# Perceiver block with long-context cross-attention, causal linear self-attention and routed MLPs

A Trainium2 kernel in raw Bass, and a series of changes to it. Each change is traced through the code, then its result is given.

The sync engine streams context tiles, key blocks and weight chunks; the tensor engine projects each tile to keys and values, forms scores and attends, while the scalar, vector and GpSimd engines apply sigmoids, normalise keys and split operands into high and low parts. Normalised keys pass through DRAM: `put_keys` writes `k_dram`, `get_keys` reads it back into `k_rows`, and `split_keys` forms `kt_hi` and `kt_lo`. Attention sums gather in `o_sum` by units, tile 0 alone and then three tiles each, after which `cross` applies `wp`, `piece` applies `qkv_w`, and linear self-attention and the MLP layers follow. Every engine runs its own stream in program order, and counting semaphores such as `k_blocked`, `k_moved`, `kt_lo_made` and `s_made` order one stream against another.

## The inputs

The reference program's inputs, by name, type and shape:

~~~text
x: float32 [1, 256, 512]
ctx_1024: float32 [1, 25088, 512]
L0_xattn_Wq: float32 [512, 512]
L0_xattn_Wk: float32 [512, 512]
L0_xattn_Wv: float32 [512, 512]
L0_xattn_gq: float32 [32]
L0_xattn_bq: float32 [32]
L0_xattn_gk: float32 [32]
L0_xattn_bk: float32 [32]
L0_xattn_Wp: float32 [512, 512]
L0_xattn_bp: float32 [512]
L0_attn_qkv_w: float32 [512, 1536]
L0_attn_qkv_b: float32 [1536]
L0_attn_out_w: float32 [512, 512]
L0_attn_out_b: float32 [512]
L0_ffn_ln_g: float32 [512]
L0_ffn_ln_b: float32 [512]
L0_ffn_router_w: float32 [512, 8]
L0_ffn_up_W: float32 [8, 512, 2048]
L0_ffn_up_b: float32 [8, 2048]
L0_ffn_down_W: float32 [8, 2048, 512]
L0_ffn_down_b: float32 [8, 512]
L0_ffn_spec0_W: float32 [2, 2048, 2048]
L0_ffn_spec0_b: float32 [2, 2048]
L0_ffn_ln0_g: float32 [2, 2048]
L0_ffn_ln0_b: float32 [2, 2048]
L0_ffn_spec1a_W: float32 [2, 2048, 1024]
L0_ffn_spec1a_b: float32 [2, 1024]
L0_ffn_spec1b_W: float32 [2, 1024, 2048]
L0_ffn_spec1b_b: float32 [2, 2048]
L0_ffn_ln1_g: float32 [2, 2048]
L0_ffn_ln1_b: float32 [2, 2048]
L0_ffn_spec2_W: float32 [2, 2048, 2048]
L0_ffn_spec2_b: float32 [2, 2048]
~~~

## The kernel

This version passes the check below. Parts that the changes do not touch are left out, as marked.

~~~python
from contextlib import ExitStack
import concourse.bass as bass
from concourse import mybir
TOK, C, H, D = 256, 512, 16, 32
NK = 25088
P = 128
TT, CT = TOK // P, C // P
KT = NK // P
HG = P // D
DR = D - 1
CR = H * DR
NG = H // HG
F, E, HALVES = 2048, 8, 2
FT = F // P
UNIT = 3
Q, K, V = 0, 1, 2
CHUNK = 2048
WR = 4
RAW = 2
LAYERS = [
    ("up0", "gelu", 4, "xn", "h1", 0),
    ("up1", "gelu", 4, "xn", "h2", 1),
# ... lines 23 to 33 left out
OUT_TILES = {"up0": 16, "up1": 16, "up2": 16, "up3": 16, "spec0": 16, "spec1a": 8, "spec1b": 16,
             "spec2": 16, "down0": 0, "down1": 0, "down2": 0, "down3": 0}
DOWNS = [name for name, kind, *_ in LAYERS if kind == "down"]
NORMS = ["spec0", "spec1b"]
NORM_OUT = {"spec0": "h2", "spec1b": "h1"}
APPLY_IN = {"spec1b": "spec0", "down2": "spec1b"}
LAST_READER = {"up0": ("down1", 1), "up1": ("down3", 1), "spec1a": ("spec0", 0), "norm spec0": ("spec1a", 0),
               "up2": ("spec1b", 0), "spec2": ("down0", 0), "norm spec1b": ("spec2", 0), "up3": ("down2", 0)}
STEPS = {
# ... lines 43 to 47 left out
SPREAD = 1.0 / (D - D ** 0.5)
def layer_chunks(name, kt):
    return (E // HALVES) if name.startswith("down") else OUT_TILES[name] * kt * P // CHUNK
ROOT_STEPS = 4
ROOT_OPS = 3 + 3 * ROOT_STEPS
CHUNKS = {n: layer_chunks(n, kt) for n, _, kt, *_ in LAYERS}
CHUNKS_HALF = sum(CHUNKS.values())
TILES_HALF = sum(OUT_TILES.values())
EARLY = {n: max(0, OUT_TILES[n] - CHUNKS[n]) for n in CHUNKS}
EARLY_HALF = sum(EARLY.values())
CHUNK_BASE, FILL_BASE, EARLY_BASE, STAGE_BASE = {}, {}, {}, {}
# ... lines 59 to 66 left out
SOURCE = {"spec0": "up0", "spec1a": "up1", "spec1b": "spec1a", "spec2": "up2",
          "down0": "spec0", "down1": "spec1b", "down2": "spec2", "down3": "up3"}
COLS, BIAS_COLS = {}, 0
# ... lines 70 to 73 left out
BIAS = {"up0": ("up_b", 0), "up1": ("up_b", 1), "up2": ("up_b", 2), "up3": ("up_b", 3),
        "spec0": ("spec0_b", 0), "spec1a": ("spec1a_b", 0), "spec1b": ("spec1b_b", 0),
        "spec2": ("spec2_b", 0)}
def perceiver_block(nc, a, out, NKT=KT):
    f32, f32r = mybir.dt.float32, mybir.dt.float32r
    ALU, ACT, AX = mybir.AluOpType, mybir.ActivationFunctionType, mybir.AxisListType.X
    last_unit = (NKT - 1) // UNIT
    life = ExitStack()
    with life:
        def sb(name, shape, dt=f32, scope=life):
            return scope.enter_context(nc.sbuf_tensor(name, shape, dt))
        def ps(name, shape, scope):
            return scope.enter_context(nc.psum_tensor(name, shape, f32))
        def sem(name):
            return life.enter_context(nc.semaphore(name))
        named = {}
        def once(name):
            if name not in named:
                named[name] = sem(name)
            return named[name]
# ... lines 94 to 203 left out
        def as_rows(t):
            return t.rearrange("p a b -> p (a b)").rearrange("p (t c) -> p t c", t=TT)
# ... lines 206 to 209 left out
        k_dram = [nc.dram_tensor(f"k_dram{i}", (P, HG, C // HG), f32).ap() for i in range(2)]
# ... lines 211 to 237 left out
        def wait(eng, s, v):
            if not isinstance(v, int) or v > 0:
                eng.wait_ge(s, v)
        def times(it, per, more):
            return per * it + more if isinstance(it, int) else it * per + more
        def tile_of(it, r, more=0):
            return times(it, 2 * UNIT, r + more)
        def unit_of(it, u, more=0):
            return times(it, 2, u + more)
        def runs_of(it, u, more=0):
            return times(it, 8, 4 * u - 2 + more)
        def moved(it, r, per=1):
            return times(it, 48 * per, 16 * per * (r // 2 + 1))
        def at(half, per_half, q, per_q, more):
            v = half * per_half + more
            return v if isinstance(q, int) and q == 0 else v + q * per_q
        def one(t, i):
            return t[:, i] if isinstance(i, int) else t[:, bass.ds(i, 1)].rearrange("p o t -> p (o t)")
        def per_row(ap2, n):
            return ap2.unsqueeze(2).to_broadcast([ap2.shape[0], ap2.shape[1], n])
        def repeat(ap2, n):
            return ap2.unsqueeze(1).to_broadcast([ap2.shape[0], n, ap2.shape[1]])
        def quads(eng, name, kt):
            n = layer_chunks(name, kt) // 4
            if n <= 2:
                yield from range(n)
            else:
                with eng.Fori(0, n) as q:
                    yield q
        def spread_tiles(name, q, i):
            if name not in APPLY_IN:
                return ()
            per = FT // CHUNKS[name]
            return range(per * (4 * q + i), per * (4 * q + i + 1))
        def hook(name, q, i):
            return STEPS.get((name, 4 * q + i), (None, None)) if isinstance(q, int) else (None, None)
        def vector_high(name, n):
            return n % 2 == 1 if name in NORMS else name.startswith("up") and n % 4 == 3
        def y_count(half, name):
            return 2 + 2 * (half * len(DOWNS) + DOWNS.index(name))
        block = life.enter_context(nc.Block())
        @block.sync
        def _(sp):
            for name, dst in (("x", x), ("wq", wq), ("wk", wk), ("wv", wv), ("head_vecs", head_vecs)):
                sp.dma_start(dst[:], a[name]).then_inc(once(name + "_in"), 16)
            def load_ctx(it, r):
                wait(sp, ctx_lo_made, tile_of(it, r, -2))
                t = tile_of(it, r)
                tile = a["ctx"][t] if isinstance(t, int) else \
                    a["ctx"][bass.ds(t, 1)].rearrange("o p n -> (o p) n")
                sp.dma_start(raw[r % 3][:].rearrange("p a b -> p (a b)"), tile).then_inc(raw_in[r % 3], 16)
            for r in range(3):
                load_ctx(0, r)
            sp.dma_start(w_raw[0][:], a["w"][0]).then_inc(w_in[0], 16)
            for name, dst in (("bias_rows", rows), ("out_w", out_w), ("ln_rows", lnv),
                              ("router_w", router_w), ("down_b", down_b), ("bias_cols", vec)):
                sp.dma_start(dst[:], a[name]).then_inc(once(name + "_in"), 16)
            def put_keys(it, r):
                sp.wait_ge(k_blocked, tile_of(it, r, 1))
                for b in range(HG):
                    sp.dma_start(k_dram[r % 2][:, b].rearrange("(q d) n -> d q n", q=HG),
                                 k_blocks[r % 2][b * D:(b + 1) * D]).then_inc(k_put[r % 2], 16)
            def get_keys(it, r):
                sp.wait_ge(k_put[r % 2], moved(it, r, HG))
                sp.dma_start(k_rows[r % 2][:], k_dram[r % 2])\
                    .then_inc(k_moved[r % 2], 16)
            def step(it, r, more=True):
                put_keys(it, r)
                if more:
                    load_ctx(it, r + 3)
                get_keys(it, r)
            def weight_part(n):
                name, dst, c, cols = ("wp", wp, n, slice(0, C)) if n < CT else \
                    ("qkv_w", qkv_w, n % CT, slice((n // CT - 1) * C, n // CT * C))
                sp.dma_start(dst[:, c, cols], a[name][:, c, cols]).then_inc(once(name + "_in"), 16)
            for r in range(18):
                step(0, r)
                if r == 2:
                    sp.wait_ge(once("q_parts_made"), 1)
                if r >= 2:
                    weight_part(r - 2)
            with sp.Fori(3, NKT // 6) as it:
                for r in range(6):
                    step(it, r)
            for r in range(NKT // 6 * 6, NKT):
                step(0, r, more=(r + 3 < NKT))
            sp.wait_ge(attended_high, last_unit + 1)
            sp.dma_start(w_raw[1][:], a["w"][1]).then_inc(w_in[1], 16)
            with sp.Fori(1, HALVES * CHUNKS_HALF // RAW) as it:
                for i in range(RAW):
                    sp.wait_ge(w_lo_made, it * RAW + (i - RAW + 1))
                    sp.dma_start(w_raw[i][:], a["w"][bass.ds(it * RAW + i, 1)]
                                 .rearrange("o p n -> (o p) n")).then_inc(w_in[i], 16)
            for i in range(TT):
                sp.wait_ge(y_read, 2 + TT * HALVES * len(DOWNS) - TT + i + 1)
                sp.dma_start(out[:, i], x[:, i]).then_inc(done, 16)
            sp.wait_ge(done, 16 * TT)
        @block.gpsimd
        def _(pool):
            g = nc.gpsimd
            own, count = sem("pool_own"), [0]
            def link(ins):
                count[0] += 1
                ins.then_inc(own, 1)
                pool.wait_ge(own, count[0])
            def deviations(n, tag):
                pool.wait_ge(once(tag + "_var"), 1)
                g.tensor_tensor(stat[:, 2, 0:n], stat[:, 3, 0:n], neg_half[:].to_broadcast([P, n]),
                                ALU.pow).then_inc(once(tag + "_dev"), 1)
# ... lines 347 to 363 left out
            def low_part(it, r):
                pool.wait_ge(ctx_hi_made, tile_of(it, r, 1))
                wait(pool, v_made, tile_of(it, r, -1))
                g.tensor_tensor(ctx_lo[r % 2][:], raw[r % 3][:], ctx_hi[r % 2][:].bitcast(f32),
                                ALU.subtract).then_inc(ctx_lo_made, 1)
            def deviation(it, r):
                pool.wait_ge(k_sum_made, tile_of(it, r, 1))
# ... lines 371 to 374 left out
                g.tensor_tensor(k_var[:, 2], k_var[:, 1], neg_half[:].to_broadcast([P, H]), ALU.pow)\
                    .then_inc(k_dev_made, 1)
            def step(it, r, last=False):
                if not last:
                    low_part(it, r + 1)
                deviation(it, r)
# ... lines 381 to 393 left out
            g.tensor_tensor(x[:], x[:], repeat(rows[:, 0], TT), ALU.add).then_inc(once("x_offset"), 1)
            pool.wait_ge(summed_low, last_unit + 1)
            pool.wait_ge(summed_high, last_unit + 1)
            link(g.memset(causal[:], 1.0))
            link(g.affine_select(out=causal[:], in_=causal[:], compare_op=ALU.is_ge, fill=0.0, base=0,
                                 pattern=[[1, P]], channel_multiplier=-1))
            g.memset(ones[:], 1.0).then_inc(once("mid_consts"), 1)
            def half_deviations(tag, first, n):
                for i in range(TT):
                    pool.wait_ge(once(tag + "_var"), i + 1)
                    cols = slice(first + n * i, first + n * (i + 1))
                    g.tensor_tensor(stat[:, 2, cols], stat[:, 3, cols], neg_half[:].to_broadcast([P, n]),
                                    ALU.pow).then_inc(once(tag + "_dev"), 1)
# ... lines 407 to 417 left out
        def _(act):
            s = nc.scalar
            def sigmoid(it, u, run):
                act.wait_ge(s_made, runs_of(it, u, run + 1))
                if run == 0:
                    wait(act, attended_first, unit_of(it, u))
                else:
                    wait(act, attended_high, unit_of(it, u))
                s.activation(probs[run][:], s_ps[:], ACT.Sigmoid).then_inc(probs_made, 1)
            def square(it, r):
# ... lines 428 to 434 left out
            def unit(it, u):
                sigmoid(it, u, 0)
                sigmoid(it, u, 1)
                square(it, UNIT * u + 1)
                sigmoid(it, u, 2)
                square(it, UNIT * u + 2)
                sigmoid(it, u, 3)
                square(it, UNIT * u + 3)
# ... lines 443 to 452 left out
            for run in range(4):
                sigmoid(0, last_unit, run)
            act.wait_ge(attended_high, last_unit + 1)
            def high(half, q, base, i):
                act.wait_ge(w_in[i % RAW], at(half, 8 * CHUNKS_HALF, q, 32, 8 * base + 16 * (i // 2 + 1)))
                act.wait_ge(w_used, at(half, CHUNKS_HALF, q, 4, base + i + 1))
                s.activation(w_hi[i][:], w_raw[i % RAW][:], ACT.Copy).then_inc(w_hi_made, 1)
# ... lines 460 to 466 left out
            def exponential(i, which):
                act.wait_ge(once("qk_min_made"), 2 * i + (1 if which == K else 2))
                part = qk_min[:, i, which * C:(which + 1) * C]
                s.activation(part, part, ACT.Exp).then_inc(once("qk_exp"), 1)
            def copy_turned(i, which):
                act.wait_ge(once("qk_turned"), 2 * i + (1 if which == K else 2))
                s.activation(qk_t[:, which, :, i * P:(i + 1) * P],
                             mid_ps[:, turned_bank[i, which]].rearrange("p (g t) -> p g t", g=NG),
                             ACT.Copy).then_inc(once("qk_t_made"), 1)
# ... lines 476 to 499 left out
            def column(key, half, q, per_q, more):
                first, per = COLS[key]
                i = at(half, per, q, per_q, first + more)
                return vec[:, i:i + 1] if isinstance(i, int) else vec[:, bass.ds(i, 1)]
            def wait_free(half, writer):
                reader, back = LAST_READER[writer]
                if half >= back:
                    act.wait_ge(w_used, (half - back) * CHUNKS_HALF + CHUNK_BASE[reader] + CHUNKS[reader] + 4)
# ... lines 508 to 567 left out
        def _(dve):
            v = nc.vector
            own, count = sem("dve_own"), [0]
            def link(ins):
                count[0] += 1
                ins.then_inc(own, 1)
                dve.wait_ge(own, count[0])
                return ins
            def low(half, q, base, i):
                dve.wait_ge(w_hi_made, at(half, CHUNKS_HALF, q, 4, base + i + 1))
                v.tensor_tensor(w_lo[i][:], w_raw[i % RAW][:], w_hi[i][:].bitcast(f32), ALU.subtract)\
                    .then_inc(w_lo_made, 1)
            def row_stats(src, tag):
                for i in range(TT):
                    link(v.bn_stats(row_stat[:, i], src[:, i]))
                    link(v.bn_aggr(row_mean[:, i], row_stat[:, i]))
                v.tensor_scalar(stat[:, 3, 0:TT], row_mean[:, :, 1], 1e-5, None, ALU.add)\
                    .then_inc(once(tag + "_var"), 1)
                dve.wait_ge(once(tag + "_dev"), 1)
            def layernorm_rows(dst, src, tag):
                row_stats(src, tag)
                for i in range(TT):
                    v.tensor_scalar(dst[:, i], src[:, i], row_mean[:, i, 0:1], stat[:, 2, i:i + 1],
                                    ALU.subtract, ALU.mult).then_inc(once(tag + "n_made"), 1)
            def layernorm(dst, src, cen, sqr, eps, tag, meanwhile):
                n, w = dst.shape[1], dst.shape[2]
                link(v.tensor_reduce(stat[:, 1, 0:n], src, AX, ALU.add))
# ... lines 595 to 604 left out
            def high_part(it, r):
                if isinstance(it, int) and 2 * UNIT * it + r >= NKT:
                    return
                dve.wait_ge(raw_in[r % 3], times(it, 32, 16 * (r // 3 + 1)))
                wait(dve, v_made, tile_of(it, r, -1))
                v.tensor_copy(ctx_hi[r % 2][:], raw[r % 3][:]).then_inc(ctx_hi_made, 1)
            def split_keys(it, r):
                dve.wait_ge(k_moved[r % 2], moved(it, r))
                if not isinstance(it, int) or r >= UNIT:
                    u, place = (r - 1) // UNIT, (r - 1) % UNIT
                    dve.wait_ge(s_made, runs_of(it, u, place + 2))
                hi, lo = (k[r % 3][:].rearrange("p g (b k) -> p b g k", b=HG) for k in (kt_hi, kt_lo))
                rows_ = k_rows[r % 2][:].rearrange("p b (g k) -> p b g k", g=NG)
                v.tensor_copy(hi, rows_).then_inc(kt_hi_made, 1)
                dve.wait_ge(kt_hi_made, tile_of(it, r, 1))
                v.tensor_tensor(lo, rows_, hi.bitcast(f32), ALU.subtract).then_inc(kt_lo_made, 1)
            def copy_values(it, r):
                dve.wait_ge(v_made, tile_of(it, r, 1))
                if not isinstance(it, int) or r >= 2 * UNIT:
                    dve.wait_ge(attended_high, unit_of(it, (r - 1) // UNIT, 0))
                v.tensor_copy(v_sb[r % 6][:], kv_ps[:, 1]).then_inc(v_copied, 1)
            def sum_squares(it, r):
                dve.wait_ge(k_sq_made, tile_of(it, r, 1))
                v.tensor_reduce(k_var[:, 0], k_sq[:], AX, ALU.add).then_inc(k_sum_made, 1)
            def normalise(it, r):
                dve.wait_ge(k_kept, tile_of(it, r, 1))
                dve.wait_ge(k_dev_made, tile_of(it, r, 1))
                wait(dve, k_blocked, tile_of(it, r))
                v.tensor_tensor(k_n[:, :, 0:DR], k_c[:], per_row(k_var[:, 2], DR), ALU.mult)\
                    .then_inc(k_normed, 1)
                dve.wait_ge(k_normed, tile_of(it, r, 1))
                wait(dve, kt_lo_made, tile_of(it, r, -1))
                v.transpose(k_blocks[r % 2][:].rearrange("p q (g k) -> p q g k", g=NG),
                            k_n[:].rearrange("p (g q) d -> p q g d", g=NG)).then_inc(k_blocked, 1)
            def sum_outputs(it, u, first=False):
                for half, attended, summed in ((0, attended_low, summed_low), (1, attended_high, summed_high)):
                    part = slice(2 * half, 2 * half + 2)
                    dve.wait_ge(attended, unit_of(it, u, 1))
                    if first:
                        v.tensor_copy(o_sum[:, part], o_ps[:, part]).then_inc(summed, 1)
                    else:
                        dve.wait_ge(summed, unit_of(it, u))
                        v.tensor_tensor(o_sum[:, part], o_sum[:, part], o_ps[:, part], ALU.add).then_inc(summed, 1)
            def step(it, r, split=True):
                high_part(it, r + 1)
                sum_squares(it, r)
                copy_values(it, r)
                normalise(it, r)
                if split:
                    split_keys(it, r - 1)
            def unit(it, u, first=False):
                sum_outputs(it, u - 1, first)
                split_keys(it, UNIT * u)
                step(it, UNIT * u + 1, split=False)
                step(it, UNIT * u + 2)
                step(it, UNIT * u + 3)
            dve.wait_ge(once("consts"), 1)
            dve.wait_ge(once("x_in"), 16)
            layernorm_rows(xn, x, "x")
            dve.wait_ge(once("wv_in"), 16)
            link(v.tensor_copy(wv_hi[:], wv[:]))
            v.tensor_tensor(wv_lo[:], wv[:], wv_hi[:].bitcast(f32), ALU.subtract)\
                .then_inc(once("wv_split"), 1)
            dve.wait_ge(once("xn_turned"), TT)
            v.tensor_copy(x_t[:], x_turned_in).then_inc(once("x_t_made"), 1)
            dve.wait_ge(once("wk_centred"), 1)
            for c in range(CT):
                wk_ps = s_ps[:, c].rearrange("p j t -> p (j t)")[:, 0:CR]
                link(v.tensor_copy(wk_hi[:, c], wk_ps))
                link(v.tensor_tensor(wk_lo[:, c], wk_ps, wk_hi[:, c].bitcast(f32), ALU.subtract))
            dve.sem_inc(once("wk_split"), 1)
            high_part(0, 0)
# ... lines 677 to 698 left out
            v.tensor_tensor(q_lo[:], q_turned_in, q_hi[:].bitcast(f32), ALU.subtract)\
                .then_inc(once("q_parts_made"), 1)
            normalise(0, 0)
            copy_values(0, 0)
# ... lines 703 to 722 left out
            for i in range(TT):
                dve.wait_ge(once("x1_dev"), i + 1)
                v.tensor_scalar(xn[:, i], x[:, i], row_mean[:, i, 0:1], stat[:, 2, i:i + 1],
                                ALU.subtract, ALU.mult).then_inc(once("x1n_made"), 1)
            for i in range(TT):
                dve.wait_ge(once("x1n_turned"), i + 1)
# ... lines 729 to 731 left out
            def with_bias(i, which, n):
                dve.wait_ge(once("piece_made"), n)
                return v.tensor_tensor(qkv[:, i, which * C:(which + 1) * C], mid_ps[:, piece_bank[i, which]],
                                       rows[:, 2 + which], ALU.add)
# ... lines 736 to 744 left out
            def normalise_queries(i):
# ... lines 746 to 748 left out
                link(v.tensor_reduce(norm[:, i], by_head[0], AX, ALU.add))
                link(v.tensor_scalar(norm[:, i], norm[:, i], 1e-6, None, ALU.add))
                link(v.reciprocal(norm[:, i], norm[:, i]))
                v.tensor_tensor(by_head[1], by_head[1], per_row(norm[:, i], D), ALU.mult)\
# ... lines 753 to 760 left out
                if i == 0:
                    low(0, 0, 0, 1)
            with_bias(1, V, 6).then_inc(once("values_made"), 1)
            dve.wait_ge(once("mid_consts"), 1)
            dve.wait_ge(once("first_scores"), 1)
            for h in range(HG):
                v.tensor_tensor(first_scores[:, h], mid_ps[:, old_bank[h]].rearrange("p (g t) -> p g t", g=NG),
                                repeat(causal[:], NG), ALU.mult).then_inc(once("first_masked"), 1)
            dve.wait_ge(once("new_scores"), 1)
            for h in range(HG):
                v.tensor_tensor(later_scores[:, h], mid_ps[:, new_bank[h]].rearrange("p (g t) -> p g t", g=NG),
                                repeat(causal[:], NG), ALU.mult).then_inc(once("later_masked"), 1)
            dve.wait_ge(once("x1_offset"), 1)
            dve.wait_ge(once("ln_rows_in"), 16)
            for i in range(TT):
                dve.wait_ge(once("self_made"), i + 1)
                link(v.tensor_tensor(x[:, i], x[:, i], mid_ps[:, self_bank[i]], ALU.add))
                dve.sem_inc(once("x2_made"), 1)
                link(v.bn_stats(row_stat[:, i], x[:, i]))
                link(v.bn_aggr(row_mean[:, i], row_stat[:, i]))
                v.tensor_scalar(stat[:, 3, 4 + 2 * i:5 + 2 * i], row_mean[:, i, 1:2], 1.0 + 1e-5, 1e-10,
                                ALU.mult, ALU.add)
                v.tensor_scalar(stat[:, 3, 5 + 2 * i:6 + 2 * i], row_mean[:, i, 1:2], 1e-5, None, ALU.add)\
                    .then_inc(once("x2_var"), 1)
                link(v.scalar_tensor_tensor(nx[:, i], x[:, i], row_mean[:, i, 0:1], lnv[:, 0],
                                            ALU.subtract, ALU.mult))
                dve.wait_ge(once("x2_dev"), i + 1)
                v.scalar_tensor_tensor(nx[:, i], nx[:, i], stat[:, 2, 4 + 2 * i:5 + 2 * i], lnv[:, 1],
                                       ALU.mult, ALU.add).then_inc(once("nx_made"), 1)
                if i == 0:
                    low(0, 0, 0, 2)
            turned = [y_ps[:, i].rearrange("p (c t) -> p c t", c=CT) for i in range(TT)]
            xn_hi, xn_lo = hid["xn"]
            for i in range(TT):
                rows_ = slice(i * P, (i + 1) * P)
                dve.wait_ge(once("nx_turned"), i + 1)
                link(v.tensor_copy(xn_hi[:, :, rows_], turned[i]))
                v.tensor_tensor(xn_lo[:, :, rows_], turned[i], xn_hi[:, :, rows_].bitcast(f32),
                                ALU.subtract).then_inc(once("xn_split"), 1)
            for i in range(TT):
                v.tensor_copy(nx_t[:, :, i * P:(i + 1) * P], turned[i]).then_inc(once("nx_t_made"), 1)
            for i in range(TT):
                v.tensor_scalar(xn[:, i], x[:, i], row_mean[:, i, 0:1], stat[:, 2, 5 + 2 * i:6 + 2 * i],
                                ALU.subtract, ALU.mult).then_inc(once("xn_rows_made"), 1)
            dve.wait_ge(once("xn_rows_made"), TT)
            v.tensor_tensor(x[:], x[:], xn[:], ALU.add).then_inc(once("x_with_rows"), 1)
            low(0, 0, 0, 3)
            dve.sem_inc(h_made, 4)
            def router_logits():
                dve.wait_ge(once("logits"), 1)
                lg = m_ps[:, 0, 0:TT * E].rearrange("p (t e) -> p t e", t=TT)
                link(v.tensor_reduce(rt[:, 2, :, 0], lg, AX, ALU.max))
                v.tensor_tensor(rt[:, 0], lg, per_row(rt[:, 2, :, 0], E), ALU.subtract)\
                    .then_inc(once("logits_less_max"), 1)
            def router_gates():
# ... lines 816 to 832 left out
                v.tensor_tensor(rt[:, 5], rt[:, 5], per_row(rt[:, 2, :, 1], E), ALU.mult)\
                    .then_inc(once("gates"), 1)
            def low_tile(half, q, per_q, name, dst, n):
                dve.wait_ge(f_read, at(half, TILES_HALF, q, per_q, FILL_BASE[name] + n + 1 + 4))
                hi, lo = (one(t, q * per_q + n) for t in hid[dst])
                if vector_high(name, n):
                    link(v.tensor_copy(hi, stage[n % 4][:]))
                v.tensor_tensor(lo, stage[n % 4][:], hi.bitcast(f32), ALU.subtract).then_inc(h_made, 1)
            def low_applied(half, norm, n):
                dve.wait_ge(applied, half * (2 * FT) + FT * NORMS.index(norm) + n + 1)
                hi, lo = (t[:, n] for t in hid[NORM_OUT[norm]])
                if vector_high(norm, n):
                    link(v.tensor_copy(hi, stage[n % 4][:]))
                v.tensor_tensor(lo, stage[n % 4][:], hi.bitcast(f32), ALU.subtract).then_inc(h_made, 1)
            def normalisation(half, step, norm):
                k0 = NORMS.index(norm) if norm else 0
                var, root, scratch = moment[:, 1], moment[:, 2], moment[:, 3]
# ... lines 850 to 868 left out
                    def follow(ins):
                        done_before[0] += 1
                        ins.then_inc(root_step, 1)
                        dve.wait_ge(root_step, done_before[0])
# ... lines 873 to 887 left out
            def clear_sum():
                v.memset(pre_sum[:], 0.0).then_inc(pre_added, 1)
            def add_to_sum(half, q, per_q, name, e, n):
                dve.wait_ge(f_read, at(half, TILES_HALF, q, per_q, FILL_BASE[name] + n + 1 + 4))
                dve.wait_ge(pre_added, at(half, 2 * (FT + 1), q, per_q, (FT + 1) * e + n + 1))
                v.tensor_tensor(pre_sum[:], pre_sum[:], one(pre, q * per_q + n), ALU.add)\
                    .then_inc(pre_added, 1)
# ... lines 895 to 903 left out
            def router_step(name, q, i):
# ... lines 905 to 907 left out
                if (name, q, i) == ("spec1b", 1, 0):
                    dve.wait_ge(once("x_with_rows"), 1)
                    for t in range(TT):
                        dve.wait_ge(y_made, t + 1)
                        v.tensor_tensor(x[:, t], x[:, t], y_ps[:, t], ALU.add).then_inc(y_read, 1)
            for half in range(HALVES):
                for name, kind, kt, src, dst, e in LAYERS:
# ... lines 915 to 940 left out
        def _(pe):
            t = nc.tensor
            def turn_rows(dst, src_rows, made, turned):
                for i in range(TT):
                    pe.wait_ge(once(made), i + 1)
                    for c in range(CT):
                        ins = t.transpose(dst(c, i), src_rows[:, i, c * P:(c + 1) * P], ident[:])
                    ins.then_inc(once(turned), 1)
            pe.wait_ge(once("consts"), 1)
            pe.wait_ge(once("wk_in"), 16)
            for c in range(CT):
                for b in range(CT):
                    dst = s_ps[:, c].rearrange("p j t -> p (j t)")[:, b * HG * DR:(b + 1) * HG * DR]
                    ins = t.matmul(dst, wk[:, b, c * P:(c + 1) * P], basis[:], start=True, stop=True)
            ins.then_inc(once("wk_centred"), 1)
            turn_rows(lambda c, i: x_turned_in[:, c, i * P:(i + 1) * P], xn, "xn_made", "xn_turned")
            pe.wait_ge(once("x_t_made"), 1)
            pe.wait_ge(once("wq_in"), 16)
            for i in range(TT):
                for c in range(CT):
                    ins = t.matmul(kv_ps[:, i], x_t[:, c, i * P:(i + 1) * P], wq[:, c],
                                   start=(c == 0), stop=(c == CT - 1))
            ins.then_inc(once("q_made"), 1)
            def project(it, r, which, c, n):
                hi, lo = ((wk_hi, wk_lo), (wv_hi, wv_lo))[which]
                left, right = ((ctx_hi, hi), (ctx_lo, hi), (ctx_hi, lo))[n]
                n_out = (CR, C)[which]
                ins = t.matmul(kv_ps[:, which, 0:n_out], left[r % 2][:, c], right[:, c],
                               start=(c == 0 and n == 0), stop=(c == CT - 1 and n == 2))
                if c == CT - 1 and n == 2:
                    ins.then_inc((k_made, v_made)[which], 1)
            def projection(it, r, first=0, last=24, summed=None):
                for m in range(first, last):
                    if m == 0:
                        pe.wait_ge(ctx_lo_made, tile_of(it, r, 1))
                        wait(pe, k_kept, tile_of(it, r))
                        if summed is not None:
                            pe.wait_ge(summed_low, unit_of(it, summed, 1))
                    if m == 12:
                        wait(pe, v_copied, tile_of(it, r))
                        if summed is not None:
                            pe.wait_ge(summed_high, unit_of(it, summed, 1))
                    project(it, r, m // 12, m % 12 // 3, m % 3)
            def slot(k, h):
                if h < 2:
                    return (h, k) if k < 2 else (4 + h, 1)
                return (2 + h, 0) if k == 0 else (h, k - 1)
            def scores(it, u, run):
                wait(pe, probs_made, runs_of(it, u, run))
                for k in range(UNIT):
                    number = UNIT * run + k
                    r, grp = UNIT * u - 2 + number // NG, number % NG
                    if k == 0 or grp == 0:
                        pe.wait_ge(kt_lo_made, tile_of(it, r, 1))
                    ins = score_group(r, grp, k, runs_of(it, u, run + 1))
                ins.then_inc(s_made, 1)
            def score_group(r, grp, k, runs):
# ... lines 998 to 1000 left out
                for n, (key, q) in enumerate(((hi, q_hi), (hi, q_lo), (lo, q_hi))):
                    for h in range(HG):
                        own = slice(D * h, D * h + D)
                        bank, side = slot(k, h)
                        ins = t.matmul(s_ps[:, bank, side], key[own, grp], q[own, grp],
# ... lines 1006 to 1009 left out
            def attend(r, grp, number, start=False):
                for h in range(HG):
                    first = P * grp + D * h
                    bank, side = slot(number % UNIT, h)
                    ins = t.matmul(o_ps[D * h:D * h + D, grp], v_sb[r % 6][:, first:first + D],
                                   probs[number // UNIT][:, bank, side], start=start, stop=False,
                                   skip_group_check=True)
                return ins
            def attend_unit(it, u):
                first = UNIT * u - 2
                pe.wait_ge(probs_made, runs_of(it, u, 4))
                pe.wait_ge(v_copied, tile_of(it, first, 2 * UNIT))
                pe.wait_ge(k_kept, tile_of(it, first, 2 * UNIT))
                for grp in range(3):
                    ins = attend(first, grp, grp, start=(grp != 1))
                ins.then_inc(attended_first, 1)
                for j in (1, 2):
                    for grp in (0, 1):
                        ins = attend(first + j, grp, NG * j + grp)
                ins.then_inc(attended_low, 1)
                attend(first, 3, 3)
                for j in (1, 2):
                    for grp in (2, 3):
                        ins = attend(first + j, grp, NG * j + grp)
                ins.then_inc(attended_high, 1)
            def unit(it, u):
                scores(it, u, 0)
                attend_unit(it, u - 1)
                scores(it, u, 1)
                projection(it, UNIT * u + 1, summed=u - 1)
                scores(it, u, 2)
                projection(it, UNIT * u + 2)
                scores(it, u, 3)
                projection(it, UNIT * u + 3)
            pe.wait_ge(once("wk_split"), 1)
            pe.wait_ge(once("wv_split"), 1)
            pe.wait_ge(once("q_read"), 1)
            projection(0, 0)
            pe.wait_ge(once("q_rows_made"), 1)
            for grp in range(NG):
                for i in range(TT):
                    ins = t.transpose(q_turned_in[:, grp, i * P:(i + 1) * P],
                                      big[1][:, i, grp * P:(grp + 1) * P], ident[:])
            ins.then_inc(once("q_turned"), 1)
            pe.wait_ge(once("q_parts_made"), 1)
            pe.sem_inc(w_used, 2)
            projection(0, 1)
            projection(0, 2)
            pe.wait_ge(kt_lo_made, 1)
            for grp in range(3):
                ins = score_group(0, grp, grp, 1)
            ins.then_inc(s_made, 1)
            projection(0, 3)
            pe.wait_ge(probs_made, 1)
            pe.sem_inc(s_begun, 2)
            score_group(0, 3, 1, 2).then_inc(s_made, 1)
            scores(0, 1, 0)
            pe.wait_ge(probs_made, 2)
            pe.wait_ge(v_copied, UNIT + 1)
            pe.wait_ge(k_kept, UNIT + 1)
            attend(0, 0, 0, start=True)
            attend(0, 1, 1).then_inc(attended_low, 1)
            attend(0, 2, 2, start=True).then_inc(attended_first, 1)
            attend(0, 3, 4).then_inc(attended_high, 1)
            scores(0, 1, 1)
            projection(0, 4, summed=0)
            scores(0, 1, 2)
            projection(0, 5)
            scores(0, 1, 3)
            projection(0, 6)
            unit(0, 2)
            with pe.Fori(0, (last_unit - 3) // 2) as it:
                unit(it, 3)
                unit(it, 4)
            first = UNIT * last_unit - 2
            scores(0, last_unit, 0)
            attend_unit(0, last_unit - 1)
            scores(0, last_unit, 1)
            pe.wait_ge(summed_low, last_unit)
            pe.wait_ge(summed_high, last_unit)
            for run in range(4):
                pe.wait_ge(probs_made, runs_of(0, last_unit, run + 1))
                for k in range(UNIT):
                    number = UNIT * run + k
                    grp = number % NG
                    ins = attend(first + number // NG, grp, number, start=(number in (0, 2)))
                    if number == NG * 2 + 1:
                        ins.then_inc(attended_low, 1)
                if run < 2:
                    scores(0, last_unit, run + 2)
            ins.then_inc(attended_high, 1)
            def cross(c, i):
                return t.matmul(mid_ps[:, cross_bank[i]], o_sum[:, c, i * P:(i + 1) * P], wp[:, c],
                                start=(c == 0), stop=(c == CT - 1))
            pe.wait_ge(once("wp_in"), 16 * CT)
            pe.wait_ge(summed_low, last_unit + 1)
            for c in range(2):
                for i in range(TT):
                    cross(c, i)
            pe.wait_ge(summed_high, last_unit + 1)
            for i in range(TT):
                cross(2, i)
                cross(3, i).then_inc(once("cross_made"), 1)
            turn_rows(lambda c, i: mid_ps[:, x1_bank[i][c // 2], c % 2 * P:(c % 2 + 1) * P], xn, "x1n_made",
                      "x1n_turned")
            def piece(i, which):
                pe.wait_ge(once("x1_t_low"), TT if which == V else i + 1)
                pe.wait_ge(once("x1_t_high"), i + 1)
                for c in range(CT):
                    ins = t.matmul(mid_ps[:, piece_bank[i, which]], mid_t[:, c, i * P:(i + 1) * P],
                                   qkv_w[:, c, which * C:(which + 1) * C], start=(c == 0), stop=(c == CT - 1))
                ins.then_inc(once("piece_made"), 1)
            def key_sums(i):
                pe.wait_ge(once("mid_consts"), 1)
                for j in range(i + 1):
                    pe.wait_ge(once("keys_made"), j + 1)
                    ins = t.matmul(mid_ps[:, key_sum_bank[i]], (causal if j == i else ones)[:],
                                   qk_new[:, j, C:2 * C], start=(j == 0), stop=(j == i))
                ins.then_inc(once("key_sums"), 1)
            def turn(i, which):
                pe.wait_ge(once("keys_made" if which == K else "queries_made"), i + 1)
                for grp in range(NG):
                    ins = t.transpose(mid_ps[:, turned_bank[i, which], grp * P:(grp + 1) * P],
                                      qk_new[:, i, which * C + grp * P:which * C + (grp + 1) * P], ident[:])
                ins.then_inc(once("qk_turned"), 1)
            def lin_scores(banks, keys, queries, made):
                for grp in range(NG):
                    for h in range(HG):
                        own = slice(D * h, D * h + D)
                        ins = t.matmul(mid_ps[:, banks[h], grp * P:(grp + 1) * P],
                                       qk_t[own, K, grp, keys * P:(keys + 1) * P],
                                       qk_t[own, Q, grp, queries * P:(queries + 1) * P], start=True, stop=True)
                ins.then_inc(once(made), 1)
            def lin_values(dst, grp, keys, scores, start, stop):
                for h in range(HG):
                    first = 2 * C + P * grp + D * h
                    ins = t.matmul(dst[D * h:D * h + D], qkv[:, keys, first:first + D], scores[:, h, grp],
                                   start=start, stop=stop, skip_group_check=True)
                return ins
            pe.wait_ge(once("qkv_w_in"), 16 * 3 * CT)
            for which in (K, Q, V):
                piece(0, which)
            key_sums(0)
            piece(1, K)
            piece(1, Q)
            turn(0, K)
            turn(0, Q)
            key_sums(1)
            piece(1, V)
            pe.sem_inc(w_used, 2)
            pe.wait_ge(once("qk_t_made"), 2)
            pe.wait_ge(once("values_made"), 1)
# ... lines 1162 to 1194 left out
            def router(name, q, i):
# ... lines 1196 to 1209 left out
                if (name, q, i) == ("spec1b", 0, 3):
                    pe.wait_ge(once("gate_t_made"), 1)
                    pe.wait_ge(once("down_b_in"), 16)
                    for t_ in range(TT):
                        t.matmul(y_ps[:, t_], gate_t[:, t_ * P:(t_ + 1) * P], down_b[:], start=True, stop=True)\
                            .then_inc(y_made, 1)
            def moments(half, step, norm):
                k0 = NORMS.index(norm) if norm else 0
                if step == "mean":
# ... lines 1219 to 1227 left out
            for half in range(HALVES):
                for name, kind, kt, src, dst, e in LAYERS:
                    s_hi, s_lo = hid[src]
                    per = OUT_TILES[name] // CHUNKS[name]
                    if src == "xn":
                        pe.wait_ge(once("xn_split"), TT)
                    def source(k):
                        if src != "xn":
                            made = STAGE_BASE[SOURCE[name]] + k + 1 + 4
                            pe.wait_ge(h_made, half * TILES_HALF + made)
# ... lines 1238 to 1274 left out
def kernel(**inputs):
# ... lines 1276 to 1281 left out
    def chunks(w):
        return w.reshape(-1, P, w.shape[1]).transpose(1, 0, 2)
    def stream(w, name):
        k, n = w.shape
        if name == "down":
            return w.reshape(E // HALVES, 4, P, n).transpose(0, 2, 1, 3).reshape(-1, P, CHUNK)
        kt = k // P
        return w.reshape(kt, P, -1, CHUNK // kt).transpose(2, 1, 0, 3).reshape(-1, P, CHUNK)
    def columns(v):
        return v.reshape(-1, P).T
# ... lines 1292 to 1324 left out
    given = {k: nc.dram_tensor(k + "_dram", v.shape, mybir.dt.from_np(v.dtype), kind="ExternalInput").ap()
             for k, v in arrays.items()}
    out = nc.dram_tensor("out_dram", (P, TT, C), mybir.dt.float32, kind="ExternalOutput").ap()
# ... lines 1328 to 1331 left out
~~~

## The check

Each version is built for the chip and then run in the instruction-level simulator with its race detector on. The run must end, and the outputs must be finite and agree with the reference within bounds. A version can fail by a data race (a PSUM bank conflict among them), a semaphore race, a deadlock, NaN or inf, wrong values, a read of memory that it has not written, or a refusal by the build. The simulator fills memory that was never written with NaN and refuses most reads of bytes that still belong to an earlier tile.

## Change 1, to the kernel above

This one passes the check and is taken as given; a later change starts from it.

~~~diff
--- before.py
+++ after.py
@@ -292,6 +292,9 @@
             for name, dst in (("bias_rows", rows), ("out_w", out_w), ("ln_rows", lnv),
                               ("router_w", router_w), ("down_b", down_b), ("bias_cols", vec)):
                 sp.dma_start(dst[:], a[name]).then_inc(once(name + "_in"), 16)
+            sp.wait_ge(once("q_parts_made"), 1)
+            for name, dst in (("wp", wp), ("qkv_w", qkv_w)):
+                sp.dma_start(dst[:], a[name]).then_inc(once(name + "_in"), 16)
             def put_keys(it, r):
                 sp.wait_ge(k_blocked, tile_of(it, r, 1))
                 for b in range(HG):
@@ -306,17 +309,7 @@
                 if more:
                     load_ctx(it, r + 3)
                 get_keys(it, r)
-            def weight_part(n):
-                name, dst, c, cols = ("wp", wp, n, slice(0, C)) if n < CT else \
-                    ("qkv_w", qkv_w, n % CT, slice((n // CT - 1) * C, n // CT * C))
-                sp.dma_start(dst[:, c, cols], a[name][:, c, cols]).then_inc(once(name + "_in"), 16)
-            for r in range(18):
-                step(0, r)
-                if r == 2:
-                    sp.wait_ge(once("q_parts_made"), 1)
-                if r >= 2:
-                    weight_part(r - 2)
-            with sp.Fori(3, NKT // 6) as it:
+            with sp.Fori(0, NKT // 6) as it:
                 for r in range(6):
                     step(it, r)
             for r in range(NKT // 6 * 6, NKT):
@@ -649,9 +642,9 @@
                 high_part(it, r + 1)
                 sum_squares(it, r)
                 copy_values(it, r)
-                normalise(it, r)
                 if split:
                     split_keys(it, r - 1)
+                normalise(it, r)
             def unit(it, u, first=False):
                 sum_outputs(it, u - 1, first)
                 split_keys(it, UNIT * u)
@@ -969,17 +962,13 @@
                                start=(c == 0 and n == 0), stop=(c == CT - 1 and n == 2))
                 if c == CT - 1 and n == 2:
                     ins.then_inc((k_made, v_made)[which], 1)
-            def projection(it, r, first=0, last=24, summed=None):
-                for m in range(first, last):
+            def projection(it, r):
+                for m in range(24):
                     if m == 0:
                         pe.wait_ge(ctx_lo_made, tile_of(it, r, 1))
                         wait(pe, k_kept, tile_of(it, r))
-                        if summed is not None:
-                            pe.wait_ge(summed_low, unit_of(it, summed, 1))
                     if m == 12:
                         wait(pe, v_copied, tile_of(it, r))
-                        if summed is not None:
-                            pe.wait_ge(summed_high, unit_of(it, summed, 1))
                     project(it, r, m // 12, m % 12 // 3, m % 3)
             def slot(k, h):
                 if h < 2:
@@ -1032,11 +1021,15 @@
                     for grp in (2, 3):
                         ins = attend(first + j, grp, NG * j + grp)
                 ins.then_inc(attended_high, 1)
+            def free_of_outputs(it, u):
+                pe.wait_ge(summed_low, unit_of(it, u, 1))
+                pe.wait_ge(summed_high, unit_of(it, u, 1))
             def unit(it, u):
                 scores(it, u, 0)
                 attend_unit(it, u - 1)
                 scores(it, u, 1)
-                projection(it, UNIT * u + 1, summed=u - 1)
+                free_of_outputs(it, u - 1)
+                projection(it, UNIT * u + 1)
                 scores(it, u, 2)
                 projection(it, UNIT * u + 2)
                 scores(it, u, 3)
@@ -1072,7 +1065,8 @@
             attend(0, 2, 2, start=True).then_inc(attended_first, 1)
             attend(0, 3, 4).then_inc(attended_high, 1)
             scores(0, 1, 1)
-            projection(0, 4, summed=0)
+            free_of_outputs(0, 0)
+            projection(0, 4)
             scores(0, 1, 2)
             projection(0, 5)
             scores(0, 1, 3)
@@ -1085,8 +1079,7 @@
             scores(0, last_unit, 0)
             attend_unit(0, last_unit - 1)
             scores(0, last_unit, 1)
-            pe.wait_ge(summed_low, last_unit)
-            pe.wait_ge(summed_high, last_unit)
+            free_of_outputs(0, last_unit - 1)
             for run in range(4):
                 pe.wait_ge(probs_made, runs_of(0, last_unit, run + 1))
                 for k in range(UNIT):
@@ -1101,7 +1094,7 @@
             def cross(c, i):
                 return t.matmul(mid_ps[:, cross_bank[i]], o_sum[:, c, i * P:(i + 1) * P], wp[:, c],
                                 start=(c == 0), stop=(c == CT - 1))
-            pe.wait_ge(once("wp_in"), 16 * CT)
+            pe.wait_ge(once("wp_in"), 16)
             pe.wait_ge(summed_low, last_unit + 1)
             for c in range(2):
                 for i in range(TT):
@@ -1146,7 +1139,7 @@
                     ins = t.matmul(dst[D * h:D * h + D], qkv[:, keys, first:first + D], scores[:, h, grp],
                                    start=start, stop=stop, skip_group_check=True)
                 return ins
-            pe.wait_ge(once("qkv_w_in"), 16 * 3 * CT)
+            pe.wait_ge(once("qkv_w_in"), 16)
             for which in (K, Q, V):
                 piece(0, which)
             key_sums(0)
~~~

## Change 2, on top of change 1

~~~diff
--- before.py
+++ after.py
@@ -309,7 +309,17 @@
                 if more:
                     load_ctx(it, r + 3)
                 get_keys(it, r)
-            with sp.Fori(0, NKT // 6) as it:
+            def weight_part(n):
+                name, dst, c, cols = ("wp", wp, n, slice(0, C)) if n < CT else \
+                    ("qkv_w", qkv_w, n % CT, slice((n // CT - 1) * C, n // CT * C))
+                sp.dma_start(dst[:, c, cols], a[name][:, c, cols]).then_inc(once(name + "_in"), 16)
+            for r in range(18):
+                step(0, r)
+                if r == 2:
+                    sp.wait_ge(once("q_parts_made"), 1)
+                if r >= 2:
+                    weight_part(r - 2)
+            with sp.Fori(3, NKT // 6) as it:
                 for r in range(6):
                     step(it, r)
             for r in range(NKT // 6 * 6, NKT):
~~~

The change brings back `weight_part` and the eighteen unrolled steps, while the whole transfers of `wp` and `qkv_w` and the waits for 16 stay. Two things are to be checked: whether every `weight_part` write is ordered against the whole transfer into the same bytes, and whether a count of 16 on `wp_in` and `qkv_w_in` means that no write to those buffers is outstanding.

The whole transfers are issued before `step(0, 0)`, and `weight_part(0)` only after `step(0, 2)`. In between, `get_keys(0, 0)` waits for `k_put[0]` at 16 * 4 = 64, the full count of the four `put_keys` transfers of tile 0. Each of those has 32 as its slowest dimension on both sides, so it uses all 16 DMA engines. The Trainium skill's DMA page states that an engine's semaphore increment lands only after every earlier write from that engine. At 64 the whole transfers have landed, so every part is issued after them.

`wp_in` can rise to 16 + 4 * 16 = 80 and `qkv_w_in` to 16 + 12 * 16 = 208, so 16 does not cover the parts. They go out in steps 2 to 17, though, and `get_keys` of tile 195 follows with 128 partitions, again on all 16 engines. `split_keys` waits for its full `k_moved[1]`, 98 * 16 = 1568. The tensor engine waits for `kt_lo_made` at 196 in the last unit's `scores`, ahead of `cross` and `piece`. No write is outstanding when they read.

Verdict: it passes the check.

Result: the version passed the check.

## Change 3, to the kernel above

~~~diff
--- before.py
+++ after.py
@@ -1101,7 +1101,7 @@
             def cross(c, i):
                 return t.matmul(mid_ps[:, cross_bank[i]], o_sum[:, c, i * P:(i + 1) * P], wp[:, c],
                                 start=(c == 0), stop=(c == CT - 1))
-            pe.wait_ge(once("wp_in"), 16 * CT)
+            pe.wait_ge(once("wp_in"), 16)
             pe.wait_ge(summed_low, last_unit + 1)
             for c in range(2):
                 for i in range(TT):
@@ -1146,7 +1146,7 @@
                     ins = t.matmul(dst[D * h:D * h + D], qkv[:, keys, first:first + D], scores[:, h, grp],
                                    start=start, stop=stop, skip_group_check=True)
                 return ins
-            pe.wait_ge(once("qkv_w_in"), 16 * 3 * CT)
+            pe.wait_ge(once("qkv_w_in"), 16)
             for which in (K, Q, V):
                 piece(0, which)
             key_sums(0)
~~~

The change lowers the tensor engine's waits on `wp_in` and `qkv_w_in` to 16 each and leaves the loads in `weight_part` as they are. Two things are to be checked: whether `wp_in` at 16 means that all `CT` parts of `wp` have landed before `cross` reads them, and whether `qkv_w_in` at 16 means the same of every part that `piece` reads.

`weight_part` sends four parts of `wp` for n = 0 to 3, each adding 16 to `wp_in`, 64 in all. The wait for 16 is thus a quarter of the total and does not by itself cover the parts that `cross` reads. What covers them is the key stream. These parts are issued in steps 2 to 5, and `get_keys` of tile 195 is issued on the same sync queue long after. It moves 128 partitions, so it uses all 16 DMA engines, and the Trainium skill's DMA page states that an engine's increment lands after every earlier write from that engine. `split_keys` waits for `k_moved[1]` at 98 * 16 = 1568, its full count, and `scores` of the last unit waits for `kt_lo_made` at 196. `cross` stands behind that in the tensor stream.

For `qkv_w`, twelve parts give 192 and go out in steps 6 to 17, all before `get_keys` of tile 195. `piece` is issued after `cross`, so the same chain puts every one of its parts in place before the first read.

Verdict: it passes the check.

Result: the version passed the check.

## Change 4, to the kernel above

~~~diff
--- before.py
+++ after.py
@@ -291,6 +291,9 @@
             sp.dma_start(w_raw[0][:], a["w"][0]).then_inc(w_in[0], 16)
             for name, dst in (("bias_rows", rows), ("out_w", out_w), ("ln_rows", lnv),
                               ("router_w", router_w), ("down_b", down_b), ("bias_cols", vec)):
+                sp.dma_start(dst[:], a[name]).then_inc(once(name + "_in"), 16)
+            sp.wait_ge(once("q_parts_made"), 1)
+            for name, dst in (("wp", wp), ("qkv_w", qkv_w)):
                 sp.dma_start(dst[:], a[name]).then_inc(once(name + "_in"), 16)
             def put_keys(it, r):
                 sp.wait_ge(k_blocked, tile_of(it, r, 1))
~~~

The change adds whole transfers of `wp` and `qkv_w` after a wait on `q_parts_made`, and keeps the `weight_part` transfers and the existing waits. Two things are to be checked: whether the whole transfer and the `weight_part` writes to the same bytes are ordered, and whether `16 * CT` on `wp_in` and `16 * 3 * CT` on `qkv_w_in` still mean that every write has landed.

The whole transfers follow the wait on `q_parts_made`, which the vector engine raises ahead of `normalise(0, 0)` and so without any key transfer. `weight_part(0)` is issued after `step(0, 2)`. Before it, `get_keys(0, 0)` waits for `k_put[0]` at 64, the four `put_keys` transfers of tile 0 at 16 each. Their slowest dimension is 32 on both sides, so all 16 DMA engines take part, and by the Trainium skill's DMA page each engine's increment lands after that engine's earlier writes. The whole transfers have landed before any part goes out, and both carry the same source bytes.

`wp_in` now totals 80 and `qkv_w_in` 208, so 64 and 192 can each be reached with one part's worth of increments missing. The parts are all issued by step 17, however. `get_keys` of tile 195 comes later, over 128 partitions and all 16 engines; `split_keys` waits for its full 1568 on `k_moved[1]`, and the last unit's `scores` waits for `kt_lo_made` at 196. `cross` and `piece` come after, so they read settled bytes.

Verdict: it passes the check.

Result: the version passed the check.
